# A change to a kernel

A Trainium2 kernel in raw Bass. Each change is traced through the code before it is run; then its result is given, and at the end why.

## The inputs

From the reference program:

~~~python
kernel_name = 'mk_audio_tower_d2_tok_audfeat1024_r4_2c41ab'
~~~

The reference program's inputs, by name, type and shape:

~~~text
x: float32 [16, 512, 250]
L0_tok_W: float32 [64, 256]
L0_tok_b: float32 [256]
L0_tok_alpha: float32 [1]
L0_attn_w_q: float32 [256, 1024]
L0_attn_w_kv: float32 [256, 2048]
L0_attn_w_out: float32 [1024, 256]
L0_ffn_Wg: float32 [256, 8]
L0_ffn_bg: float32 [8]
L0_ffn_W1: float32 [8, 256, 256]
L0_ffn_b1: float32 [8, 256]
L0_ffn_W2: float32 [8, 256, 256]
L0_ffn_b2: float32 [8, 256]
L1_attn_Wq: float32 [256, 256]
L1_attn_Wk: float32 [256, 256]
L1_attn_Wv: float32 [256, 256]
L1_attn_Wo: float32 [256, 256]
L1_attn_Wd: float32 [1, 256]
L1_attn_bd: float32 [1]
L1_attn_out_scale: float32 [1]
L1_ffn_gate_w: float32 [32, 256]
L1_ffn_w_gate_up: float32 [32, 256, 256]
L1_ffn_w_down: float32 [32, 128, 256]
L1_ffn_shared_w_gate_up: float32 [256, 256]
L1_ffn_shared_w_down: float32 [128, 256]
~~~

## The kernel

This version passes the check below. Parts that the changes do not touch are left out, as marked.

~~~python
import concourse.bass as bass
# ... lines 2 to 7 stand in the diff
ALU = mybir.AluOpType
ACT = mybir.ActivationFunctionType
AX = mybir.AxisListType
B, L, N = 16, 512, 250
D = 256
KF = 64
HT = N // 2
NT = 2 * B
DC = D // 128
H, HD = 16, 64
PAIRS = H // 2
EPS = 1e-5
E0 = 8
XROWS = B * N + 128
TILES0 = (B * N + E0 * 127) // 128
E1, TOPK, CAP1 = 32, 4, 256
ZROWS = 4
ROW = D + 2 * TOPK + 1
OUTROWS = 1 + B * N + CAP1
I1 = 128
C_DCT, C_COS, C_SIN, C_ID = 0, 256, 256 + N, 256 + 2 * N
C_MASK = C_ID + 128
C_UP = C_MASK + HT
C_IOTA = C_UP + HT
C_PART = C_IOTA + 32
C_SEQ = C_PART + 1
C_M128 = C_SEQ + 64
C_TRI = C_M128 + NT
# ... lines 36 to 42 left out
STEPS = [[("xT", 0), ("q", 0), ("k", 0), ("turn", 2)],
         [("v", 0), ("freq", 0), ("turn", 3)],
# ... lines 45 to 50 left out
PROLOGUE = [("freq", 0), ("tok", 0), ("xT", 0), ("freq", 1), ("tok", 1)] + UNITS
def in_step(b, t):
    names = STEPS[t]
    if isinstance(b, int):
        if b == 0:
            names = [n for n in names if n[0] != "proj" and n not in (("turn", 2), ("turn", 3))]
        if b >= B - 2:
            names = [n for n in names if n[0] not in ("freq", "tok")]
# ... lines 59 to 65 left out
class Step:
    def __init__(self, i, par):
        self.i, self.par = i, par
        self.b = 2 * i + par
    def gen(self, name):
        i, b = (self.i, self.b) if isinstance(self.i, int) else (1, 2 + self.par)
        k = len(PROLOGUE) + sum(len(in_batch(e)) for e in range(b)) + in_batch(self.b).index(name)
        per_two = len(in_batch(2))
        return k % 2, k // 2 + 1 + per_two * (self.i - i)
    def before(self):
        return Step(self.i, 0) if self.par else Step(self.i - 1, 1)
def within(b):
    return not isinstance(b, int) or 0 <= b < B
class Start:
    def gen(self, name):
        k = PROLOGUE.index(name)
        return k % 2, k // 2 + 1
def wait_for(eng, s, n):
    if not (isinstance(n, int) and n < 1):
        eng.wait_ge(s, n)
def stage_attention0(nc, g, x, w, xe, out):
    ctx = ExitStack()
    with ctx:
        def sb(name, shape, dt=F32):
            return ctx.enter_context(nc.sbuf_tensor(name, shape, dt))
        def sem(name):
            return ctx.enter_context(nc.semaphore(name))
        h, cst, mhalf = g.h, g.cst, g.mhalf
        idb = sb("idb", [HT, HT], BF16)
# ... lines 95 to 102 stand in the diff
        stats = sb("stats", [HT, 2, 6])
# ... lines 104 to 110 stand in the diff
        rot = sb("rot", [128, 2, 2 * N])
        qT = sb("qT", [128, 2, PAIRS, N])
        kT = sb("kT", [128, 2, PAIRS, N])
        v = sb("v", [HT, 2, 2, H * HD])
        nmax = sb("nmax", [HT, 2, 2, 2])
        sums = sb("sums", [HT, 2, 2, 4])
        rinv = sb("rinv", [HT, 2, 2, 4])
        pr = sb("pr", [HT, 2, 2, 3 * HT])
        prT = sb("prT", [HT, 2, 3 * HT])
        o = sb("o", [HT, 2, H * HD])
        oT = sb("oT", [128, 8, N])
        gen = [ctx.enter_context(nc.psum_tensor(f"gen{i}", [128, 512], F32)) for i in range(2)]
        S = ctx.enter_context(nc.psum_tensor("Sp", [128, 2, 512], F32))
# ... lines 124 to 129 stand in the diff
        x_in = sem("x_in")
        filled = [sem("filled0"), sem("filled1")]
        emptied = [sem("emptied0"), sem("emptied1")]
        s_full = sem("s_full")
        nmax_set = sem("nmax_set")
        exped = sem("exped")
        pt_full = sem("pt_full")
        pt_out0 = sem("pt_out0")
        pt_out1 = sem("pt_out1")
        av_done = sem("av_done")
        rinv_set = sem("rinv_set")
        o_set = sem("o_set")
        shuf_set = sem("shuf_set")
        rot_set = sem("rot_set")
        cos_set = sem("cos_set")
        roped = sem("roped")
        ln_stat, ln_mv, ln_eps, ln_pow, ln_done = (sem(n) for n in ("ln_stat", "ln_mv", "ln_eps", "ln_pow", "ln_done"))
# ... lines 147 to 155 stand in the diff
            return bank[:, 0:2 * width].rearrange("p (a n) -> p a n", a=2)
        def x_of(b):
            return x[bass.ds(b, 1), :, :].rearrange("b (p c) n -> p (b c) n", c=4)
        @block.sync
        def _(sp):
# ... lines 161 to 176 stand in the diff
                sp.dma_start(xin[:, :, :], x_of(s.b + 3)).then_inc(x_in, 16)
            body(Step(0, 0))
            body(Step(0, 1))
            with sp.Fori(1, B // 2 - 2) as i:
                body(Step(i, 0))
                body(Step(i, 1))
            body(Step(B // 2 - 2, 0))
            sp.wait_ge(xe_clear, 16 * (E1 * CAP1 // (128 * ZROWS) + CAP1 // 128))
        @block.tensor
        def _(pe):
            def fill(s, name):
                bank, n = s.gen(name)
                wait_for(pe, emptied[bank], n - 1)
                return gen[bank], filled[bank]
            def after(s, name):
                bank, n = s.gen(name)
                pe.wait_ge(emptied[bank], n)
            def freq_product(s, name, b):
                pe.wait_ge(x_in, 16 * b + 16)
                g, done = fill(s, name)
                for c in range(4):
                    mm = pe.matmul(g[0:KF, 0:N], cst[:, C_DCT + KF * c:C_DCT + KF * c + KF], xin[:, c, :],
                                   start=(c == 0), stop=(c == 3))
                mm.then_inc(done, 1)
            def tok_product(s, name, freq_name):
                g, done = fill(s, name)
                after(s, freq_name)
                for it in range(2):
                    mm = pe.matmul(g[0:HT, D * it:D * it + D], freq[:, HT * it:HT * it + HT], tokw[:, :],
                                   start=True, stop=True)
                mm.then_inc(done, 1)
            def turn_xn(s, name, b):
                g, done = fill(s, name)
                pe.wait_ge(ln_done, b + 1)
                for c in range(DC):
                    for it in range(2):
# ... lines 213 to 234 stand in the diff
                wait_for(pe, exped, PAIRS * s.b + t)
                for it in range(2):
                    for hd in range(2):
                        r = slice(64 * hd, 64 * hd + 64)
                        at = HT * it
                        pe.matmul(S[0:HT, hd, at:at + HT * (it + 1)], qT[r, s.par, t, at:at + HT],
                                  kT[r, s.par, t, 0:HT * (it + 1)], start=True, stop=False)
                    for hd in range(2):
                        mm = pe.matmul(S[0:HT, hd, 2 * HT * it:2 * HT * it + HT], maskb[:, :], idb[:, :],
                                       start=False, stop=True)
                mm.then_inc(s_full, 1)
            def turn_probs(s, t):
                pe.wait_ge(exped, PAIRS * s.b + t + 1)
                wait_for(pe, pt_out0, PAIRS * s.b + t)
                wait_for(pe, pt_out1, PAIRS * s.b + t)
                for hd in range(2):
                    for j in range(3):
                        mm = pe.transpose(PT[0:HT, hd, HT * j:HT * j + HT], pr[:, t % 2, hd, HT * j:HT * j + HT],
                                          ident[0:HT, 0:HT])
                mm.then_inc(pt_full, 1)
            def weigh_values(s, t):
                grp = t // 2
                pe.wait_ge(pt_out0, PAIRS * s.b + t + 1)
                pe.wait_ge(pt_out1, PAIRS * s.b + t + 1)
                if t % 2 == 0:
                    wait_for(pe, o_set, 4 * s.b + grp - 1)
                for hd in range(2):
                    hh = 2 * t + hd
                    hc = slice(HD * hh, HD * hh + HD)
                    at = HD * (hh % 4)
                    pe.matmul(O[grp % 2][0:HT, at:at + HD], prT[:, hd, 0:HT], v[:, s.par, 0, hc],
                              start=True, stop=True)
                    pe.matmul(O[grp % 2][0:HT, 256 + at:256 + at + HD], prT[:, hd, HT:2 * HT], v[:, s.par, 0, hc],
                              start=True, stop=False)
                    mm = pe.matmul(O[grp % 2][0:HT, 256 + at:256 + at + HD], prT[:, hd, 2 * HT:3 * HT],
                                   v[:, s.par, 1, hc], start=False, stop=True)
                mm.then_inc(av_done, 1)
            def turn_o(s, grp, b):
                g, done = fill(s, ("turn", grp))
                pe.wait_ge(o_set, 4 * b + grp + 1)
                for cc in range(2):
                    for it in range(2):
                        at = N * cc + HT * it
                        mm = pe.transpose(g[:, at:at + HT], o[:, it, 256 * grp + 128 * cc:256 * grp + 128 * cc + 128],
                                          ident[0:HT, 0:HT])
                mm.then_inc(done, 1)
            def project(s, it):
# ... lines 282 to 285 left out
                for c in range(8):
                    mm = pe.matmul(g[0:HT, 0:D], oT[:, c, HT * it:HT * it + HT], wo[:, c, :], start=(c == 0), stop=(c == 7))
                mm.then_inc(done, 1)
            def body(s):
                before = s.before()
                for t in range(PAIRS):
                    p = (s, t - 1) if t else (before, PAIRS - 1)
                    names = in_step(s.b, t)
                    if ("xT", 0) in names:
                        turn_xn(s, ("xT", 0), s.b + 1)
                    if within(s.b):
                        scores(s, t)
                    if within(p[0].b):
                        turn_probs(*p)
                    if ("xT", 0) in names:
                        after(s, ("xT", 0))
                    for n in names:
                        if n in UNITS:
                            unit(s, n)
                        elif n[0] == "proj":
                            project(s, n[1])
                        elif n[0] == "freq":
                            freq_product(s, n, s.b + 2)
                        elif n[0] == "tok":
                            tok_product(s, n, ("freq", 0))
                    if within(p[0].b):
                        weigh_values(*p)
                    for n in names:
                        if n[0] == "turn":
                            turn_o(s, n[1], s.b if n[1] < 2 else before.b)
            st = Start()
            pe.wait_ge(loaded, LOADED)
            pe.wait_ge(ones_set, 2)
            pe.wait_ge(const_b, 2)
            freq_product(st, ("freq", 0), 0)
            tok_product(st, ("tok", 0), ("freq", 0))
            turn_xn(st, ("xT", 0), 0)
# ... lines 323 to 330 stand in the diff
                body(Step(i, 0))
                body(Step(i, 1))
            for b in range(B - 2, B + 1):
                body(Step(b // 2, b % 2))
        @block.scalar
        def _(act):
            def evict(s, name, dst, src, scale=None):
                bank, n = s.gen(name)
                act.wait_ge(filled[bank], n)
                if scale is None:
                    act.copy(dst, src(gen[bank])).then_inc(emptied[bank], 1)
                else:
# ... lines 343 to 350 stand in the diff
                    evict(s, u, v[:, par, j // 2, 512 * (j % 2):512 * (j % 2) + 512], lambda g: g[0:HT, :])
                else:
                    k = QK.index(u)
                    n = len(QK) * b + k - 1
                    wait_for(act, cos_set, n)
                    wait_for(act, shuf_set, n)
                    evict(s, u, raw[:, k % 2, :], lambda g: g[:, 0:2 * N], scale=HD ** -0.5 if kind == "q" else None)
            def exponentials(s, t):
                act.wait_ge(nmax_set, PAIRS * s.b + t + 1)
                grp = t // 2
                for it in range(2):
                    for hd in range(2):
                        c = slice(HT * it, HT * it + HT * (it + 1))
                        e = act.activation(pr[:, t % 2, hd, c], S[0:HT, hd, c], ACT.Exp,
                                           bias=nmax[:, t % 2, it, hd:hd + 1],
                                           accum_out=sums[:, grp % 2, it, 2 * (t % 2) + hd:2 * (t % 2) + hd + 1])
                e.then_inc(exped, 1)
            def probs_out(s, t):
                act.wait_ge(pt_full, PAIRS * s.b + t + 1)
                act.copy(prT[:, 0, :], PT[0:HT, 0, 0:3 * HT]).then_inc(pt_out0, 1)
            def tok_out(s, name, b):
                bank, n = s.gen(name)
                act.wait_ge(filled[bank], n)
                act.activation(h[:, bass.ds(b * (2 * D), 2 * D)], gen[bank][0:HT, :], ACT.Copy,
                               scale=alpha[:, 0:1]).then_inc(emptied[bank], 1)
            def turn_out(s, grp):
                evict(s, ("turn", grp), oT[:, 2 * grp:2 * grp + 2, :], halves)
            def body(s):
                before = s.before()
                for t in range(PAIRS):
# ... lines 381 to 387 stand in the diff
                        exponentials(s, t)
                    for n in names:
                        if n in UNITS:
                            unit_out(s, n, 1 - s.par, s.b + 1)
                        elif n[0] == "freq":
                            freq_out(s, n)
                        elif n[0] == "tok":
                            tok_out(s, n, s.b + 2)
                        elif n[0] == "turn":
                            turn_out(s, n[1])
            st = Start()
            act.wait_ge(loaded, LOADED)
            act.copy(idb[:, :], cst[0:HT, C_ID:C_ID + HT]).then_inc(const_b, 1)
            act.copy(maskb[:, :], cst[0:HT, C_MASK:C_MASK + HT]).then_inc(const_b, 1)
# ... lines 402 to 410 stand in the diff
            body(Step(0, 1))
            with act.Fori(1, B // 2 - 1) as i:
                body(Step(i, 0))
                body(Step(i, 1))
            for b in range(B - 2, B + 1):
                body(Step(b // 2, b % 2))
        @block.vector
        def _(dve):
            def settle(s, n):
                dve.wait_ge(s, n)
                dve.memset(scrap[0:1, 0:1], 0.0)
            def h_tiles(b):
                return h[:, bass.ds(b * (2 * D), 2 * D)]
            def norm_stats(s, name, b):
                bank, n = s.gen(name)
                settle(emptied[bank], n)
                for it in range(2):
                    dve.bn_stats(stats[:, it, :], h[:, bass.ds(b * (2 * D) + D * it, D)]).then_inc(ln_stat, 1)
                settle(ln_stat, 2 * b + 2)
                for it in range(2):
                    dve.bn_aggr(mv[:, it, :], stats[:, it, :]).then_inc(ln_mv, 1)
                dve.wait_ge(ln_mv, 2 * b + 2)
                dve.tensor_scalar(rstd[:, :], mv[:, :, 1], EPS, None, ALU.add).then_inc(ln_eps, 1)
            def norm(b):
                dve.wait_ge(ln_pow, b + 1)
                for it in range(2):
# ... lines 437 to 442 stand in the diff
                    e = dve.tensor_reduce(nmax[:, t % 2, it, :], S[0:HT, :, HT * it:HT * it + HT * (it + 1)],
                                          AX.X, ALU.max, negate=True)
                e.then_inc(nmax_set, 1)
            def probs_out(s, t):
                dve.wait_ge(pt_full, PAIRS * s.b + t + 1)
                dve.tensor_copy(prT[:, 1, :], PT[0:HT, 1, 0:3 * HT]).then_inc(pt_out1, 1)
            def rope_parts(s, u, par, b):
                kind, j = u
                k = QK.index(u)
                bank, n = s.gen(u)
                cos = cst[:, C_COS:C_COS + N].unsqueeze(1).broadcast_to([128, 2, N])
                src = raw[:, k % 2, :].rearrange("p (a n) -> p a n", a=2)
                dve.wait_ge(emptied[bank], n)
                wait_for(dve, roped, len(QK) * b + k - 1)
                dve.tensor_tensor(rope_to(u, par), src, cos, ALU.mult).then_inc(cos_set, 1)
                dve.stream_shuffle(rot[:, k % 2, :], raw[:, k % 2, :], [(i + 16) % 32 for i in range(32)]).then_inc(shuf_set, 1)
            def rope_sum(u, par, b):
                k = QK.index(u)
                turned = rot[:, k % 2, :].rearrange("p (a n) -> p a n", a=2)
                dve.wait_ge(cos_set, len(QK) * b + k + 1)
                dve.wait_ge(rot_set, len(QK) * b + k + 1)
                dve.tensor_tensor(rope_to(u, par), rope_to(u, par), turned, ALU.add).then_inc(roped, 1)
            def rope_to(u, par):
                return (qT if u[0] == "q" else kT)[:, par, 2 * u[1]:2 * u[1] + 2, :]
            def normalise(s, grp):
                G = 4 * s.b + grp + 1
                dve.wait_ge(av_done, PAIRS * s.b + 2 * grp + 2)
                dve.reciprocal(rinv[:, grp % 2, :, :], sums[:, grp % 2, :, :]).then_inc(rinv_set, 1)
                dve.wait_ge(rinv_set, G)
                for it in range(2):
                    e = dve.tensor_tensor(o[:, it, 256 * grp:256 * grp + 256].rearrange("p (h d) -> p h d", d=HD),
                                      O[grp % 2][0:HT, 256 * it:256 * it + 256].rearrange("p (h d) -> p h d", d=HD),
                                      rinv[:, grp % 2, it, :].unsqueeze(2).broadcast_to([HT, 4, HD]), ALU.mult)
                e.then_inc(o_set, 1)
            def add_attention(s, it, b):
                bank, n = s.gen(("proj", it))
                tile = h[:, bass.ds(b * (2 * D) + D * it, D)]
                dve.wait_ge(filled[bank], n)
                dve.tensor_tensor(tile, gen[bank][0:HT, 0:D], tile, ALU.add).then_inc(emptied[bank], 1)
            def body(s):
                before = s.before()
# ... lines 484 to 489 stand in the diff
                        probs_out(*p)
                    if t == 1 and within(before.b):
                        normalise(before, 3)
                    if t in (3, 5, 7) and within(s.b):
                        normalise(s, (t - 3) // 2)
                    if t == 0 and within(s.b) and within(before.b):
                        rope_sum(QK[-1], s.par, s.b)
                    if t and within(s.b + 1):
                        rope_sum(QK[t - 1], 1 - s.par, s.b + 1)
                    if within(s.b + 1):
                        rope_parts(s, QK[t], 1 - s.par, s.b + 1)
                    if t == 4 and within(s.b + 2):
                        norm_stats(s, ("tok", 0), s.b + 2)
                    if t == 5 and within(s.b + 2):
                        norm(s.b + 2)
                    for n in names:
                        if n[0] == "proj":
                            add_attention(s, n[1], before.b)
            st = Start()
            dve.memset(freq[KF:KF + 1, :], 1.0).then_inc(ones_set, 1)
            dve.memset(zeros[:, :], 0.0).then_inc(xe_zero, 1)
            dve.memset(g.onesb[:, :], 1.0)
# ... lines 512 to 521 stand in the diff
            body(Step(0, 0))
            body(Step(0, 1))
            with dve.Fori(1, B // 2 - 1) as i:
                body(Step(i, 0))
                body(Step(i, 1))
            for b in range(B - 2, B + 1):
                body(Step(b // 2, b % 2))
        @block.gpsimd
        def _(pool):
            def power(b):
                pool.wait_ge(ln_eps, b + 1)
                pool.tensor_tensor(rstd[:, :], rstd[:, :], mhalf[:, :], ALU.pow).then_inc(ln_pow, 1)
            def times_sine(b, k):
                pool.wait_ge(shuf_set, len(QK) * b + k + 1)
                turned = rot[:, k % 2, :].rearrange("p (a n) -> p a n", a=2)
                pool.tensor_tensor(turned, turned, cst[:, C_SIN:C_SIN + N].unsqueeze(1).broadcast_to([128, 2, N]),
                                   ALU.mult).then_inc(rot_set, 1)
            def body(s):
                for k in range(len(QK)):
                    if within(s.b + 1):
                        times_sine(s.b + 1, k)
                    if k == 4 and within(s.b + 2):
                        power(s.b + 2)
            pool.memset(mhalf[:, :], -0.5).then_inc(ones_set, 1)
            pool.wait_ge(ones_set, 2)
            pool.wait_ge(loaded, LOADED)
            power(0)
            power(1)
# ... lines 550 to 558 left out
def stage_ffn0(nc, g, w, xs, ys):
    ctx = ExitStack()
    with ctx:
        def sb(name, shape, dt=F32):
            return ctx.enter_context(nc.sbuf_tensor(name, shape, dt))
        def sem(name):
            s = ctx.enter_context(nc.semaphore(name))
            assert not used_before(nc, [s])
            return s
        def ps(name):
            return ctx.enter_context(nc.psum_tensor(name, [128, 512], F32))
# ... lines 570 to 576 left out
        xT = sb("b_xT", [128, DC, N])
# ... lines 578 to 611 left out
        gate_in, w_in = sem("b_gate_in"), sem("b_w_in")
        ln_stat, ln_mv, ln_eps, ln_pow, ln_done = (sem("b_" + n) for n in ("ln_stat", "ln_mv", "ln_eps", "ln_pow", "ln_done"))
        t_full, t_out = sem("b_t_full"), sem("b_t_out")
        lg_full, lg_out = sem("b_lg_full"), sem("b_lg_out")
        topped, indexed, picked, hot_set = (sem("b_" + n) for n in ("topped", "indexed", "picked", "hot_set"))
        rank_full, ranked, masked, rowed, row_set, counted = (sem("b_" + n) for n in ("rank_full", "ranked", "masked", "rowed", "row_set", "counted"))
        scattered = [sem(f"b_scattered{i}") for i in range(SLOTS)]
        zeroed, padded, chain, tabled, pad_set = (sem("b_" + n) for n in ("zeroed", "padded", "chain", "tabled", "pad_set"))
# ... lines 620 to 622 left out
        def _(sp):
            sp.dma_start(wgate[:, :, :], w["L0_ffn_Wg"].rearrange("(c p) e -> p c e", p=128)).then_inc(gate_in, 16)
            sp.dma_start(bgate[:, :], w["L0_ffn_bg"].rearrange("(a e) -> a e", a=1).broadcast_to([HT, E0])).then_inc(gate_in, 16)
            for e in range(E0):
                at = slice(DC * D * e, DC * D * (e + 1))
                for dst, src in ((w1, w["L0_ffn_W1"]), (w2, w["L0_ffn_W2"])):
                    sp.dma_start(dst[:, at].rearrange("p (c i) -> p c i", c=DC),
                                 src[e].rearrange("(c p) i -> p c i", p=128)).then_inc(w_in, 16)
            for dst, src in ((b1, w["L0_ffn_b1"]), (b2, w["L0_ffn_b2"])):
                sp.dma_start(dst[:, :], src.rearrange("(a e) i -> a (e i)", a=1).broadcast_to([128, E0 * D])).then_inc(w_in, 16)
        @block.tensor
        def _(pe):
# ... lines 635 to 641 left out
            def logits(b):
                pe.wait_ge(t_out, b + 1)
                pe.wait_ge(lg_out, b)
                for it in range(2):
                    for c in range(DC):
                        mm = pe.matmul(lps[0:HT, E0 * it:E0 * it + E0], xT[:, c, HT * it:HT * it + HT],
# ... lines 648 to 674 left out
        def _(act):
            def turn_out(b):
# ... lines 677 to 679 left out
                act.copy(xT[:, :, :], tps[:, 0:2 * N].rearrange("p (c n) -> p c n", c=DC)).then_inc(t_out, 1)
# ... lines 681 to 685 left out
        def _(dve):
# ... lines 687 to 689 left out
            def norm(b, slot, i):
# ... lines 691 to 700 left out
                for it in range(2):
                    e = dve.tensor_scalar(xn[:, slot, it, :], h[:, bass.ds(b * (2 * D) + D * it, D)], mv[:, it, 0:1],
                                          rstd[:, it:it + 1], ALU.subtract, ALU.mult)
# ... lines 704 to 762 left out
            then(dve.tensor_tensor(padf[:, :], fill_row[:, :], cst[:, C_BASE0:C_BASE0 + E0], ALU.subtract))
# ... lines 764 to 769 left out
            then(dve.tensor_tensor(shift[:, :], tend[:, :], ntile[:, :], ALU.subtract))
            then(dve.scalar_tensor_tensor(out=shift[:, :], in0=shift[:, :], scalar=128.0, in1=cst[:, C_BASE0:C_BASE0 + E0],
                                          op0=ALU.mult, op1=ALU.subtract))
# ... lines 773 to 786 left out
            then(dve.scalar_tensor_tensor(out=te[:, 2, :], in0=cst[0:1, C_SEQ:C_SEQ + TILES0], scalar=128.0, in1=te[:, 2, :],
                                          op0=ALU.mult, op1=ALU.subtract))
# ... lines 789 to 830 left out
        x_in = [sem(f"b_x_in{i}") for i in range(RING)]
        xgt_full, xgt_out, a_full, a_pre, a_act, at_full, at_out, y_full, y_set = (sem("b_" + n) for n in (
            "xgt_full", "xgt_out", "a_full", "a_pre", "a_act", "at_full", "at_out", "y_full", "y_set"))
        y_out = [sem(f"b_y_out{i}") for i in range(RING)]
# ... lines 835 to 837 left out
        def _(sp):
# ... lines 839 to 842 left out
            def load(s, r, i):
# ... lines 844 to 846 left out
                sp.dma_start(xg[:, r, :], xs[bass.ds(first, 128), :]).then_inc(x_in[r], 16)
# ... lines 848 to 861 left out
        def _(pe):
            pe.wait_ge(tabled, 2)
            pe.wait_ge(counted, B)
            pe.wait_ge(w_in, W_IN)
            def turn_x(s, r, i):
                pe.wait_ge(x_in[r], 16 * i + 16)
# ... lines 868 to 916 left out
        def _(act):
            def xT_out(s, r):
                act.wait_ge(xgt_full, s + 1)
                act.copy(xgT[:, r, :], pxT[:, 0:D]).then_inc(xgt_out, 1)
# ... lines 921 to 923 left out
            def aT_out(s, r):
                act.wait_ge(at_full, s + 1)
                act.copy(aT[:, r, :], paT[:, 0:D]).then_inc(at_out, 1)
            xT_out(0, 0)
            xT_out(1, 1)
            gelu(0, 0)
            with act.Fori(0, TILES0 // RING - 1) as i:
                for r in range(RING):
# ... lines 932 to 934 left out
                    xT_out(s + 2, (r + 2) % RING)
            for r in range(RING):
# ... lines 937 to 940 left out
                if r == 0:
                    xT_out(s + 2, 2)
        @block.vector
        def _(dve):
            dve.wait_ge(tabled, 2)
            dve.wait_ge(w_in, W_IN)
# ... lines 947 to 969 left out
def stage_attention1(nc, g, w, ys, xe):
    ctx = ExitStack()
    with ctx:
        def sb(name, shape, dt=F32):
            return ctx.enter_context(nc.sbuf_tensor("c_" + name, shape, dt))
        def ps(name):
            return ctx.enter_context(nc.psum_tensor("c_" + name, [128, 512], F32))
        taken = []
        def sem(name):
            taken.append(ctx.enter_context(nc.semaphore(name)))
            return taken[-1]
        def sems(names):
            return [sem("c_" + n) for n in names.split()]
        h, cst = g.h, g.cst
        ident = cst[:, C_ID:C_ID + 128]
        E, K, CAP = E1, TOPK, CAP1
        wraw = sb("wraw", [128, 4, DC, D])
# ... lines 987 to 998 left out
        xT = sb("xT", [128, DC, N])
# ... lines 1000 to 1034 left out
        dec2 = sem("c_dec2")
# ... lines 1036 to 1041 left out
        rowi_set = sem("c_rowi_set")
        scattered = sems("scattered0 scattered1")
        assert not used_before(nc, taken)
        g.ffn1_sems = {name: g.sem("d_" + name) for name in FFN1_SEMS.split()}
        loads = [(wraw[:, n, :, :], w[name].rearrange("(c p) d -> p c d", p=128))
                 for n, name in enumerate(("L1_attn_Wq", "L1_attn_Wk", "L1_attn_Wv", "L1_attn_Wo"))]
# ... lines 1048 to 1052 left out
        class At:
            def __init__(self, k, par, half=None):
                self.k, self.par = k, par
                self.half = k // 2 if half is None else half
# ... lines 1057 to 1070 left out
        def _(sp):
            for dst, src in loads:
                sp.dma_start(dst, src).then_inc(loaded, 16)
# ... lines 1074 to 1078 left out
        def _(pe):
            pe.wait_ge(loaded, LOADED)
            for n, bank in enumerate((pq, pk, pv, po)):
                for c in range(DC):
                    for r in range(DC):
                        mm = pe.transpose(bank[:, D * c + 128 * r:D * c + 128 * r + 128],
                                          wraw[:, n, r, 128 * c:128 * c + 128], ident)
# ... lines 1086 to 1090 left out
            def turn(dst_full, src):
                for c in range(DC):
                    for it in range(2):
                        mm = pe.transpose(pT[:, N * c + HT * it:N * c + HT * it + HT],
                                          src[:, it, 128 * c:128 * c + 128], ident[0:HT, 0:HT])
                mm.then_inc(dst_full, 1)
            def step(s):
                k = s.k
                if s.now:
# ... lines 1100 to 1102 left out
                    for st in range(2):
                        for c in range(DC):
                            mm = pe.matmul(psc[0:HT, HT * st:HT * st + HT * (st + 1)], kT[:, c, HT * st:HT * st + HT],
                                           qT[:, c, 0:HT * (st + 1)], start=(c == 0), stop=(c == DC - 1))
# ... lines 1107 to 1114 left out
                if s.next:
                    pe.wait_ge(t3_out, k + 2)
                    for n, (bank, full, out) in enumerate(((pq, q_full, q_out), (pk, k_full, k_out))):
# ... lines 1118 to 1121 left out
                        for a in range(DC):
                            for c in range(DC):
                                mm = pe.matmul(bank[:, N * a:N * a + N], wT[:, n, c, 128 * a:128 * a + 128], xT[:, c, :],
                                               start=(c == 0), stop=(c == DC - 1))
                        if n:
                            for it in range(2):
                                for c in range(DC):
                                    mm = pe.matmul(bank[0:HT, 2 * N + it:2 * N + it + 1], xT[:, c, HT * it:HT * it + HT],
# ... lines 1130 to 1141 left out
                if s.next:
                    if not (isinstance(k, int) and k < 0):
                        pe.wait_ge(v_out, k + 1)
                    for it in range(2):
                        for c in range(DC):
                            mm = pe.matmul(pv[0:HT, D * it:D * it + D], xT[:, c, HT * it:HT * it + HT], wT[:, 2, c, :],
# ... lines 1148 to 1181 left out
        def _(act):
            for n, bank in enumerate((pq, pk, pv, po)):
                act.wait_ge(turned, n + 1)
                act.copy(wT[:, n, :, :], bank[:, :].rearrange("p (c e) -> p c e", c=DC)).then_inc(turned_out, 1)
            act.wait_ge(turned, 5)
            act.copy(gT[:, :, :], psm[:, 0:DC * E].rearrange("p (c e) -> p c e", c=DC)).then_inc(turned_out, 1)
            act.mul(nbd[:, :], nbd[:, :], -1.0).then_inc(zeroed, 1)
            def halves(bank):
                return bank[:, 0:2 * N].rearrange("p (c n) -> p c n", c=DC)
            def step(s):
                k = s.k
                if s.past:
                    act.wait_ge(t4_full, k)
                    act.copy(xTr[:, :, :], halves(pT)).then_inc(t4_out, 1)
                    act.copy(g.xTs[:, :, bass.ds(N * k - N, N)], halves(pT)).then_inc(t4_kept, 1)
                if s.next:
                    act.wait_ge(q_full, k + 2)
                    act.copy(qT[:, :, :], halves(pq)).then_inc(q_out, 1)
                    act.wait_ge(k_full, k + 2)
                    act.copy(kT[:, :, :], halves(pk)).then_inc(k_out, 1)
                    act.activation(dec[:, 0, :], pk[0:HT, 2 * N:2 * N + 2], ACT.Exp, bias=nbd[:, 0:1], scale=-1.0).then_inc(dec_exp, 1)
                if s.now:
                    act.wait_ge(r_full, k + 1)
                    act.copy(rT[:, :, :], halves(pr)).then_inc(r_out, 1)
                if s.next:
                    act.wait_ge(v_full, k + 2)
                    act.copy(v[:, :, :], pv[0:HT, :].rearrange("p (t d) -> p t d", t=2)).then_inc(v_out, 1)
# ... lines 1209 to 1213 left out
                    for st in range(2):
                        e = act.activation(wgt[:, HT * st:HT * st + HT * (st + 1)],
                                           cst[0:HT, C_DIST + HT * st:C_DIST + HT * st + HT * (st + 1)], ACT.Exp,
                                           scale=dec[:, 3, st:st + 1])
# ... lines 1218 to 1224 left out
                if s.soon:
                    act.wait_ge(t3_full, k + 3)
                    act.copy(xT[:, :, :], halves(pT)).then_inc(t3_out, 1)
            run_steps(act, step)
        @block.vector
        def _(dve):
# ... lines 1231 to 1246 left out
            def scale(b, n, power, dst, done):
                dve.wait_ge(power, b + 1)
                for it in range(2):
                    e = dve.tensor_scalar(dst[:, it, :], h_tile(b, it), mv[:, n, it, 0:1], rstd[:, n, it:it + 1],
                                          ALU.subtract, ALU.mult)
# ... lines 1252 to 1260 left out
            def step(s):
# ... lines 1262 to 1266 left out
                if s.past:
                    if not isinstance(k, int) or k >= 3:
                        dve.wait_ge(scattered[1 - s.par], 16 * 2 * K * (s.half - (1 - s.par)))
                    scale(k - 1, 1, pow4, xr[:, 1 - s.par, :, 0:D], norm4)
                if s.soon:
                    b = k + 2
                    dve.wait_ge(fetched[s.par], 32 * (s.half + 2))
# ... lines 1274 to 1285 left out
                if s.past:
# ... lines 1287 to 1302 left out
                    with nc.allow_low_precision(reason="a sum of 0 and 1 that is at most 1"):
# ... lines 1304 to 1383 left out
x_in2 x_in3 w_in0 w_in1 w_in2 w_in3 added0 added1
t_full t_out gu_full gs_set a_set dn_full y_set
weighing weighed placed marked zeroed base_out dumps_set"""
def stage_ffn1(nc, g, w, xe, out):
    ctx = ExitStack()
    with ctx:
        def sb(name, shape, dt=F32):
            return ctx.enter_context(nc.sbuf_tensor("d_" + name, shape, dt))
        def ps(name):
            return ctx.enter_context(nc.psum_tensor("d_" + name, [128, 512], F32))
# ... lines 1394 to 1397 left out
        E, K, CAP = E1, TOPK, CAP1
        RING = 4
        AHEAD = RING - 1
        CT = CAP // 128
# ... lines 1402 to 1408 left out
        xT = sb("xT", [128, 2, DC, CAP])
        yo = sb("yo", [128, 2, CT, D])
        hit = sb("hit", [128, 2, CT, K])
        part = sb("part", [128, 2, CT, K])
# ... lines 1413 to 1420 left out
        x_in = sems("x_in0 x_in1 x_in2 x_in3")
        w_in = sems("w_in0 w_in1 w_in2 w_in3")
# ... lines 1423 to 1428 left out
        def _(sp):
            sp.dma_start(swg[:, :, :], w["L1_ffn_shared_w_gate_up"].rearrange("(c p) i -> p c i", p=128)).then_inc(sw_in, 16)
            sp.dma_start(swd[:, :], w["L1_ffn_shared_w_down"]).then_inc(sw_in, 16)
            def load(e, r, first=False):
# ... lines 1433 to 1437 left out
                sp.dma_start(x[:, r, :, :], xe[bass.ds(e * CAP, CAP), :].rearrange("(a p) d -> p a d", p=128)).then_inc(x_in[r], 16)
                sp.dma_start(wgu[:, r, :, :], w["L1_ffn_w_gate_up"][bass.ds(e, 1), :, :].rearrange(
                    "e (c p) i -> p (e c) i", p=128)).then_inc(w_in[r], 16)
                sp.dma_start(wdn[:, r, :], w["L1_ffn_w_down"][bass.ds(e, 1), :, :].rearrange("e i d -> (e i) d")).then_inc(w_in[r], 16)
# ... lines 1442 to 1453 left out
        def _(pe):
# ... lines 1455 to 1495 left out
            def turn(e, r, i):
                pe.wait_ge(x_in[r], 16 * i + 16)
# ... lines 1498 to 1503 left out
            def up(e, r, i):
                pe.wait_ge(w_in[r], 32 * i + 32)
                pe.wait_ge(t_out, e + 1)
                pe.wait_ge(a_set, e - 1) if not isinstance(e, int) or e > 1 else None
                for n in range(2):
                    for c in range(DC):
                        mm = pe.matmul(pgu[r % 2][:, CAP * n:CAP * n + CAP], wgu[:, r, c, I1 * n:I1 * n + I1],
                                       xT[:, r % 2, c, :], start=(c == 0), stop=(c == DC - 1))
# ... lines 1512 to 1538 left out
        def _(act):
# ... lines 1540 to 1550 left out
            def turn_out(e, r):
# ... lines 1552 to 1554 left out
                act.copy(xT[:, r % 2, :, :], pT[r % 2][:, :].rearrange("p (c n) -> p c n", c=DC)).then_inc(t_out, 1)
# ... lines 1556 to 1573 left out
        def _(dve):
# ... lines 1575 to 1595 left out
            def weigh(e, r, i):
                p = r % 2
                tag = x[:, r, :, D:ROW]
                dve.wait_ge(x_in[r], 16 * i + 16)
# ... lines 1600 to 1607 left out
                dve.tensor_tensor(part[:, p, :, :], hit[:, p, :, :], tag[:, :, 0:K], ALU.mult).then_inc(weighing, 1)
# ... lines 1609 to 1611 left out
                dve.tensor_reduce(gate[:, r, :], part[:, p, :, :], AX.X, ALU.add).then_inc(weighed, 1)
# ... lines 1613 to 1666 left out
def audio_tower(nc, x, w, out):
    ctx = ExitStack()
    with ctx:
        def sb(name, shape, dt=F32):
            return ctx.enter_context(nc.sbuf_tensor(name, shape, dt))
        g = Shared()
        g.sem = lambda name: ctx.enter_context(nc.semaphore(name))
# ... lines 1674 to 1679 left out
        xe = nc.dram_tensor("xe", (E1 * CAP1, ROW), F32, kind="Internal").ap()
        xs = nc.dram_tensor("xs", (E0 * XROWS, D), F32, kind="Internal").ap()
        ys = nc.dram_tensor("ys", (128 * TILES0, D), F32, kind="Internal").ap()
# ... lines 1683 to 1687 left out
_INS = ["x", "L0_tok_W", "L0_tok_b", "L0_tok_alpha", "L0_attn_w_q", "L0_attn_w_kv", "L0_attn_w_out",
# ... lines 1689 to 1691 left out
def constants():
# ... lines 1693 to 1700 left out
    d = np.arange(128) % HD
# ... lines 1702 to 1719 left out
def kernel(**inputs):
# ... lines 1721 to 1727 left out
    for name, a in given.items():
        arrays[f"in_{name}_dram"] = a
        aps[name] = nc.dram_tensor(f"in_{name}_dram", a.shape, mybir.dt.from_np(a.dtype), kind="ExternalInput").ap()
    out = nc.dram_tensor("out_0_dram", (OUTROWS, D), F32, kind="ExternalOutput").ap()
# ... lines 1732 to 1734 left out
~~~

## The check

Each version is built for the chip and then run in the instruction-level simulator with its race detector on. The run must end, and the outputs must be finite and agree with the reference within bounds. A version can fail by a data race, a semaphore race, a deadlock, NaN or inf, wrong values, a read of memory that it has not written, or a refusal by the build. The simulator fills memory that was never written with NaN and refuses most reads of bytes that still belong to an earlier tile.

## Change 1, to the kernel above

~~~diff
--- before.py
+++ after.py
@@ -2,6 +2,7 @@
 from concourse import mybir
 from contextlib import ExitStack
 F32 = mybir.dt.float32
+F32R = mybir.dt.float32r
 BF16 = mybir.dt.bfloat16
 I32 = mybir.dt.int32
 U32 = mybir.dt.uint32
@@ -95,8 +96,8 @@
         maskb = sb("maskb", [HT, HT], BF16)
         tokw = sb("tokw", [KF + 1, D])
         alpha = sb("alpha", [HT, 1])
-        wq = sb("wq", [128, DC, H * HD])
-        wkv = sb("wkv", [128, DC, 2 * H * HD])
+        wraw = sb("wraw", [128, 2, DC, 512])
+        wqkv = sb("wqkv", [128, 2, DC, 3 * H * HD], F32R)
         wo = sb("wo", [128, 8, D])
         xin = sb("xin", [128, 4, N])
         freq = sb("freq", [KF + 1, N])
@@ -104,7 +105,7 @@
         mv = sb("mv", [HT, 2, 2])
         rstd = sb("rstd", [HT, 2])
         xn = sb("xn", [HT, 2, D])
-        xT = sb("xT", [128, DC, N])
+        xT = sb("xT", [128, 2, DC, N], F32R)
         scrap = sb("scrap", [1, 1])
         zeros = sb("zeros", [128, ZROWS * ROW])
         raw = sb("raw", [128, 2, 2 * N])
@@ -124,6 +125,11 @@
         PT = ctx.enter_context(nc.psum_tensor("PT", [128, 2, 512], F32))
         O = [ctx.enter_context(nc.psum_tensor(f"O{i}", [128, 512], F32)) for i in range(2)]
         loaded = sem("loaded")
+        wo_in = sem("wo_in")
+        w_in = [sem("w_in0"), sem("w_in1")]
+        w_high = sem("w_high")
+        w_split = sem("w_split")
+        xT_high = sem("xT_high")
         ones_set = sem("ones_set")
         const_b = sem("const_b")
         xe_zero, xe_clear = sem("xe_zero"), sem("xe_clear")
@@ -147,9 +153,8 @@
         ident = cst[:, C_ID:C_ID + 128]
         loads = [(cst[:, :], w["consts"]), (tokw[0:KF, :], w["L0_tok_W"]), (tokw[KF:KF + 1, :], w["L0_tok_b"].rearrange("(a d) -> a d", a=1)),
                  (alpha[:, :], w["L0_tok_alpha"].rearrange("(a d) -> a d", a=1).broadcast_to([HT, 1])),
-                 (wq[:, :, :], w["L0_attn_w_q"].rearrange("(c p) n -> p c n", p=128)),
-                 (wkv[:, :, :], w["L0_attn_w_kv"].rearrange("(c p) n -> p c n", p=128)),
-                 (wo[:, :, :], w["L0_attn_w_out"].rearrange("(c p) n -> p c n", p=128))]
+                 ]
+        chunks = [(w["L0_attn_w_q"], 0), (w["L0_attn_w_q"], 1)] + [(w["L0_attn_w_kv"], n) for n in range(4)]
         LOADED = 16 * len(loads)
         block = ctx.enter_context(nc.Block())
         def halves(bank, width=N):
@@ -161,16 +166,24 @@
             for dst, src in loads:
                 sp.dma_start(dst, src).then_inc(loaded, 16)
             sp.dma_start(xin[:, :, :], x_of(0)).then_inc(x_in, 16)
+            for n, (src, part) in enumerate(chunks):
+                if n >= 2:
+                    sp.wait_ge(w_split, n - 1)
+                sp.dma_start(wraw[:, n % 2, :, :], src[:, 512 * part:512 * part + 512].rearrange(
+                    "(c p) n -> p c n", p=128)).then_inc(w_in[n % 2], 16)
+            sp.dma_start(wo[:, :, :], w["L0_attn_w_out"].rearrange("(c p) n -> p c n", p=128)).then_inc(wo_in, 16)
+            bank, n = Start().gen(("freq", 0))
+            sp.wait_ge(emptied[bank], n)
+            sp.dma_start(xin[:, :, :], x_of(1)).then_inc(x_in, 16)
             sp.wait_ge(xe_zero, 1)
             for r in range(E1 * CAP1 // (128 * ZROWS)):
                 sp.dma_start(xe[128 * ZROWS * r:128 * ZROWS * (r + 1), :].rearrange("(p a) d -> p (a d)", a=ZROWS),
                              zeros[:, :]).then_inc(xe_clear, 16)
             for t in range(CAP1 // 128):
                 sp.dma_start(out[OUTROWS - 128 * (t + 1):OUTROWS - 128 * t, :], zeros[:, 0:D]).then_inc(xe_clear, 16)
-            for b in range(2):
-                bank, n = Start().gen(("freq", b))
-                sp.wait_ge(emptied[bank], n)
-                sp.dma_start(xin[:, :, :], x_of(b + 1)).then_inc(x_in, 16)
+            bank, n = Start().gen(("freq", 1))
+            sp.wait_ge(emptied[bank], n)
+            sp.dma_start(xin[:, :, :], x_of(2)).then_inc(x_in, 16)
             def body(s):
                 bank, n = s.gen(("freq", 0))
                 sp.wait_ge(emptied[bank], n)
@@ -213,22 +226,24 @@
                         mm = pe.transpose(g[:, N * c + HT * it:N * c + HT * it + HT],
                                           xn[:, it, 128 * c:128 * c + 128], ident[0:HT, 0:HT])
                 mm.then_inc(done, 1)
+            def exact(dst, lhs, rhs):
+                for n, (x_part, y_part) in enumerate(((0, 0), (0, 1), (1, 0))):
+                    for c in range(DC):
+                        mm = pe.matmul(dst, lhs(x_part, c), rhs(y_part, c), start=(n + c == 0), stop=(n + c == DC + 1))
+                return mm
             def unit(s, u):
                 kind, j = u
                 g, done = fill(s, u)
                 if kind == "v":
                     it, half = j // 2, j % 2
-                    for c in range(DC):
-                        mm = pe.matmul(g[0:HT, :], xT[:, c, HT * it:HT * it + HT],
-                                       wkv[:, c, H * HD + 512 * half:H * HD + 512 * half + 512],
-                                       start=(c == 0), stop=(c == DC - 1))
+                    col = 2 * H * HD + 512 * half
+                    mm = exact(g[0:HT, :], lambda p, c: xT[:, p, c, HT * it:HT * it + HT],
+                               lambda p, c: wqkv[:, p, c, col:col + 512])
                 else:
-                    wt = wq if kind == "q" else wkv
                     for a in range(2):
-                        col = 128 * (2 * j + a)
-                        for c in range(DC):
-                            mm = pe.matmul(g[:, N * a:N * a + N], wt[:, c, col:col + 128], xT[:, c, :],
-                                           start=(c == 0), stop=(c == DC - 1))
+                        col = (H * HD if kind == "k" else 0) + 128 * (2 * j + a)
+                        mm = exact(g[:, N * a:N * a + N], lambda p, c: wqkv[:, p, c, col:col + 128],
+                                   lambda p, c: xT[:, p, c, :])
                 mm.then_inc(done, 1)
             def scores(s, t):
                 pe.wait_ge(roped, len(QK) * s.b + 2 * (t // 2) + 2)
@@ -323,8 +338,10 @@
             after(st, ("xT", 0))
             freq_product(st, ("freq", 1), 1)
             tok_product(st, ("tok", 1), ("freq", 1))
+            pe.wait_ge(w_split, len(chunks))
             for u in UNITS:
                 unit(st, u)
+            pe.wait_ge(wo_in, 16)
             body(Step(0, 0))
             body(Step(0, 1))
             with pe.Fori(1, B // 2 - 1) as i:
@@ -343,8 +360,10 @@
                     act.mul(dst, src(gen[bank]), scale).then_inc(emptied[bank], 1)
             def freq_out(s, name):
                 evict(s, name, freq[0:KF, :], lambda g: g[0:KF, 0:N])
-            def xT_out(s, name):
-                evict(s, name, xT[:, :, :], halves)
+            def xT_high_out(s, name):
+                bank, n = s.gen(name)
+                act.wait_ge(filled[bank], n)
+                act.copy(xT[:, 0, :, :], halves(gen[bank])).then_inc(xT_high, 1)
             def unit_out(s, u, par, b):
                 kind, j = u
                 if kind == "v":
@@ -381,7 +400,7 @@
                     p = (s, t - 1) if t else (before, PAIRS - 1)
                     names = in_step(s.b, t)
                     if ("xT", 0) in names:
-                        xT_out(s, ("xT", 0))
+                        xT_high_out(s, ("xT", 0))
                     if within(p[0].b):
                         probs_out(*p)
                     if within(s.b):
@@ -402,9 +421,12 @@
             act.copy(g.upb[:, :], cst[0:HT, C_UP:C_UP + HT])
             freq_out(st, ("freq", 0))
             tok_out(st, ("tok", 0), 0)
-            xT_out(st, ("xT", 0))
+            xT_high_out(st, ("xT", 0))
             freq_out(st, ("freq", 1))
             tok_out(st, ("tok", 1), 1)
+            for n in range(len(chunks)):
+                act.wait_ge(w_in[n % 2], 16 * (n // 2) + 16)
+                act.copy(wqkv[:, 0, :, 512 * n:512 * n + 512], wraw[:, n % 2, :, :]).then_inc(w_high, 1)
             for u in UNITS:
                 unit_out(st, u, 0, 0)
             body(Step(0, 0))
@@ -437,6 +459,11 @@
                     e = dve.tensor_scalar(xn[:, it, :], h[:, bass.ds(b * (2 * D) + D * it, D)], mv[:, it, 0:1],
                                           rstd[:, it:it + 1], ALU.subtract, ALU.mult)
                 e.then_inc(ln_done, 1)
+            def xT_low_out(s, name, b):
+                bank, n = s.gen(name)
+                dve.wait_ge(xT_high, b + 1)
+                dve.tensor_tensor(xT[:, 1, :, :], halves(gen[bank]), xT[:, 0, :, :].bitcast(F32),
+                                  ALU.subtract).then_inc(emptied[bank], 1)
             def maxima(s, t):
                 dve.wait_ge(s_full, PAIRS * s.b + t + 1)
                 for it in range(2):
@@ -484,6 +511,8 @@
                 for t in range(PAIRS):
                     p = (s, t - 1) if t else (before, PAIRS - 1)
                     names = in_step(s.b, t)
+                    if ("xT", 0) in names:
+                        xT_low_out(s, ("xT", 0), s.b + 1)
                     if within(s.b):
                         maxima(s, t)
                     if within(p[0].b):
@@ -512,10 +541,14 @@
             dve.wait_ge(loaded, LOADED)
             norm_stats(st, ("tok", 0), 0)
             norm(0)
-            bank, n = st.gen(("xT", 0))
+            xT_low_out(st, ("xT", 0), 0)
             norm_stats(st, ("tok", 1), 1)
-            dve.wait_ge(filled[bank], n)
             norm(1)
+            for n in range(len(chunks)):
+                dve.wait_ge(w_high, n + 1)
+                at = slice(512 * n, 512 * n + 512)
+                dve.tensor_tensor(wqkv[:, 1, :, at], wraw[:, n % 2, :, :], wqkv[:, 0, :, at].bitcast(F32),
+                                  ALU.subtract).then_inc(w_split, 1)
             for u in QK:
                 rope_parts(st, u, 0, 0)
                 rope_sum(u, 0, 0)
~~~

### Trace

1. The diff, in order.
- Adds the `F32R` name.
- `wq`, `wkv` go; `wraw` [128,2,DC,512] F32 and `wqkv` [128,2,DC,3072] F32R come.
- `xT` becomes [128,2,DC,N] F32R.
- New semaphores `wo_in`, `w_in[0..1]`, `w_high`, `w_split`, `xT_high`.
- `loads` keeps 4 entries; `chunks` has 6, two from `w_q` and four from `w_kv`.
- SP: after `x_of(0)` come the six chunk loads, `wo`, the wait for freq 0, `x_of(1)`, the zero fills, the wait for freq 1, `x_of(2)`.
- PE: `exact` issues three products per output; waits on `w_split` and `wo_in` before units and bodies.
- ACT: `xT_high_out` increments `xT_high`; the start gains a chunk copy loop.
- DVE: `xT_low_out` increments `emptied`; it stands at the head of each step that has `xT`; the start gains a chunk subtract loop; `dve.wait_ge(filled[bank], n)` is removed.

2. Space. The weights go from 8192+16384 = 24576 B per partition to 8192+49152 = 57344 B, and `xT` from 2000 to 4000 B, a growth of 34768 B. The shared tensors of `audio_tower` (lines 1674 to 1679) are left out, so no total can be formed.

3. `exact`. `start=(n + c == 0)` is true only at n=0, c=0. `stop=(n + c == DC + 1)`, which is 3, is true only at n=2, c=1. The six matmuls form one group: high·high, high·low, low·high. For q and k, the a=1 group opens after the a=0 group has closed, in disjoint columns of the bank. Clearing bits then keeps the finished data, as the Trainium skill's PSUM page says of `first_mm`. Output widths are 250 and 512 columns, inside one 2 KiB bank.

4. Columns. Chunks 0 and 1 fill 0..1023 with q; chunks 2..5 fill 1024..3071 with k then v. `col` is H*HD=1024 onward for k and 2*H*HD=2048+512*half for v. The old `wkv` offset for v, `H * HD`, maps to 2048. They match.

5. Operands. Both matmul operands are F32R. `xT_low_out` has one PSUM input and one SBUF input. The subtract over chunks has two SBUF inputs, both starting at partition 0. The Trainium skill does not say what the builder asks of F32R sizes such as the 125-column stationary slice, so that stays open.

6. `xT` in the steady loop. ACT waits `filled[bank]`, copies, and increments `xT_high`; DVE waits `xT_high >= b + 1`. For Start that is 1; for body s it is s.b+2, and ACT has made one increment per batch by then. Could ACT overwrite `xT[:, 0]` while DVE still reads it? PE passes `after(s, ("xT", 0))`, which needs DVE's increment of `emptied`, before it can fill the next `xT`, so the next ACT write is ordered. Could DVE's wait at t=0 form a cycle? `turn_xn` stands before `scores` on PE and needs `ln_done` from the previous body's t=5, earlier on DVE. None appears there.

7. The removed `filled` wait protected `xn` against `norm(1)`. `xT_low_out(st, ("xT", 0), 0)` waits for `xT_high >= 1`, and ACT makes that increment only after `filled` for the same bank. Closed by `act.wait_ge(filled[bank], n)`.

8. The `wraw` slots. Chunk 2 reuses slot 0 after `sp.wait_ge(w_split, 1)`; the DVE subtract of chunk 0 comes after `w_high >= 1`, so both readers are done. Chunk 5 waits for 4, meaning chunk 3 is split. ACT waits `w_in[n % 2]` at 16, 16, 32, 32, 48, 48. Slot reuse is sound if progress is possible.

9. Is progress possible in the prologue? SP program order: `loads`, `x_of(0)` (x_in reaches 16), chunk 0, chunk 1, then at n=2 `sp.wait_ge(w_split, n - 1)`, which is 1. Only after the chunk loop and `wo` does SP issue `x_of(1)`. Who raises `w_split` to 1? Only the DVE loop, after `dve.wait_ge(w_high, 1)`.

10. DVE reaches that loop after `norm_stats(st, ("tok", 1), 1)` and `norm(1)`. `PROLOGUE.index(("tok", 1))` is 4, giving bank 0, n=3, so `norm_stats` waits `emptied[0] >= 3`. Bank 0 increments in order: freq 0 (ACT), xT 0 (DVE), tok 1 (ACT). The third needs `tok_out(st, ("tok", 1), 1)`, hence PE's `tok_product` for tok 1. That product waits through `after` for freq 1 to be emptied.

11. Freq 1 comes from `freq_product(st, ("freq", 1), 1)`, whose first line is `pe.wait_ge(x_in, 16 * b + 16)`, which is 32. `x_in` is 16 from `x_of(0)`, and the second 16 comes only from `x_of(1)`, behind SP's wait of step 9. No other line increments `x_in`.

12. ACT closes the same ring: its `w_high` loop stands after `freq_out(st, ("freq", 1))` and `tok_out(st, ("tok", 1), 1)`, the first waiting on `filled[1] >= 2`, which PE never gives. So `w_high` stays 0 and `w_split` stays 0.

13. Could an engine slip past? Each wait stands in its queue's program order, and two slots cover only chunks 0 and 1. Values at the stop: x_in 16, w_in 16 and 16, w_high 0, w_split 0, emptied[0] 2, emptied[1] 1. SP waits w_split 1, PE waits x_in 32, ACT waits filled[1] 2, DVE waits emptied[0] 3. The old order had no chunk wait before `x_of(1)`.

14. Weighing. The cycle SP → DVE → ACT/PE → SP arises on every schedule, in the prologue, before any output is complete. The space total and F32R size rules remain open, but no printed line shows a breach. The forecast is a hang, with a build refusal as the lesser possibility.

Verdict before the run: it deadlocks (chance of passing: 3 in 100).

### Result

The version deadlocked.

~~~text
DeadlockException: Deadlock detected!
simulate(): machine quiescent with 40 timeline(s) still parked — deadlock:
  core 0 I-152: parked on SemWait { wait: SyncWait { sync_type: semaphore, id: 111, ant_name: Some("x_in"), wait_mode: sem_ge_imm, wait_value: Some(32), wait_reg: None }, receive_overhead_ns: 12 }
  core 0 I-2765: parked on SemWait { wait: SyncWait { sync_type: semaphore, id: 113, ant_name: Some("filled1"), wait_mode: sem_ge_imm, wait_value: Some(2), wait_reg: None }, receive_overhead_ns: 8 }
  core 0 I-3585: parked on SemWait { wait: SyncWait { sync_type: semaphore, id: 114, ant_name: Some("emptied0"), wait_mode: sem_ge_imm, wait_value: Some(3), wait_reg: None }, receive_overhead_ns: 7 }
[cut]
~~~

## Trying a fix

Steps 9 to 13 found this ring. I-152 is PE parked on `x_in` at 32, I-2765 is ACT on `filled1` at 2 and I-3585 is DVE on `emptied0` at 3. The message is cut before SP's wait. `x_of(1)` must precede the first `w_split` wait.

~~~diff
--- before.py
+++ after.py
@@ -167,4 +167,7 @@
                 sp.dma_start(dst, src).then_inc(loaded, 16)
             sp.dma_start(xin[:, :, :], x_of(0)).then_inc(x_in, 16)
+            bank, n = Start().gen(("freq", 0))
+            sp.wait_ge(emptied[bank], n)
+            sp.dma_start(xin[:, :, :], x_of(1)).then_inc(x_in, 16)
             for n, (src, part) in enumerate(chunks):
                 if n >= 2:
@@ -173,7 +176,4 @@
                     "(c p) n -> p c n", p=128)).then_inc(w_in[n % 2], 16)
             sp.dma_start(wo[:, :, :], w["L0_attn_w_out"].rearrange("(c p) n -> p c n", p=128)).then_inc(wo_in, 16)
-            bank, n = Start().gen(("freq", 0))
-            sp.wait_ge(emptied[bank], n)
-            sp.dma_start(xin[:, :, :], x_of(1)).then_inc(x_in, 16)
             sp.wait_ge(xe_zero, 1)
             for r in range(E1 * CAP1 // (128 * ZROWS)):
~~~

The wait for freq 0 needs only `loaded`, the start semaphores and `x_of(0)`, none of which rests on a chunk. `x_in` then reaches 32, freq 1 and tok 1 proceed, and ACT and DVE reach their chunk loops, which free the `wraw` slots. The increments and SBUF use stay the same. The run got past the build, so what remains is a hidden race or a precision shortfall in the split F32R products; neither shows in the printed lines. Chance of passing: 86 in 100.

The patched version passed the check.

The run confirms that the ring is gone and that the version passes; it was not run on a chip. The patch cures the fault. It gives up the issue of chunks 0 and 1 before the wait for freq 0. "`x_of(1)` must precede the first `w_split` wait" is too strong: moving both chunk loops, ACT's ahead of `freq_out(st, ("freq", 1))` and DVE's ahead of `norm_stats(st, ("tok", 1), 1)`, would also open the ring.

## Why change 1 failed

The deciding rule comes from the code: a wait blocks all that follows it in its own program, so a load behind a wait cannot feed the engines that must satisfy that wait. Before the change, SP had no wait on a weight chunk ahead of `x_of(1)`. The Trainium skill's page on debugging hangs lists unsatisfiable semaphore waits as a cause, so a chip would hang too (not run).

The trace in hindsight. The forecast before the first run was right. Steps 9 to 12 decided it, and step 13's waits for PE, ACT and DVE are borne out; SP's wait and the counts reached are not in the printed part. Step 11 is false in "No other line increments `x_in`": the loads of `x_of(2)` and `x_of(s.b + 3)` also do, but both stand behind the same SP wait, so the ring holds. The patched version keeps the F32R operands, the new buffers, the semaphores and `exact`, and its pass settles for this check the space and F32R doubts of steps 2 and 5. Step 2's total rested on left-out lines and was rightly left unformed. No second fault showed.

To carry over. When a wait, such as one for the reuse of a slot, is put into an in-order queue ahead of existing work, trace whether the engines that must satisfy it need that later work first, directly or through another engine.
